# A change to a kernel

A Trainium2 kernel in Tile. Each change is traced through the code before it is run; then its result is given, and at the end why.

## The inputs

The reference program's inputs, by name, type and shape:

~~~text
L0_attn_x: float32 [16, 256, 128]
L0_attn_in_proj_w: float32 [512, 128]
L0_attn_conv_w: float32 [256, 1, 4]
L0_attn_conv_b: float32 [256]
L0_attn_x_proj_w: float32 [40, 256]
L0_attn_dt_proj_w: float32 [256, 8]
L0_attn_dt_proj_b: float32 [256]
L0_attn_A_log: float32 [256, 16]
L0_attn_D: float32 [256]
L0_attn_out_proj_w: float32 [128, 256]
L0_attn_ln1_g: float32 [128]
L0_attn_ln1_b: float32 [128]
L0_attn_ln2_g: float32 [128]
L0_attn_ln2_b: float32 [128]
L0_attn_ffn_w1: float32 [512, 128]
L0_attn_ffn_b1: float32 [512]
L0_attn_ffn_w2: float32 [128, 512]
L0_attn_ffn_b2: float32 [128]
L0_ffn_Wg: float32 [8, 128, 512]
L0_ffn_Wu: float32 [8, 128, 512]
L0_ffn_Wd: float32 [8, 512, 128]
~~~

## The kernel

This version passes the check below.

~~~python
from contextlib import ExitStack
import concourse.bass as bass
import concourse.tile as tile
from concourse import mybir
from concourse.masks import make_identity
from concourse._compat import with_exitstack
FP = mybir.dt.float32
AF = mybir.ActivationFunctionType
ALU = mybir.AluOpType
P = 128
L = 256
DM = 128
NH = 2
NS = 16
DTR = 8
KC = 4
TB = 512
NSEQ = TB // L
NTT = TB // P
NE = 8
NF = 4
NC = 2
NU = NS // NC * NH
UPE = NU // NE
LAG = 3
EPS = 1e-5
@with_exitstack
def kernel_body(
    ctx: ExitStack,
    tc: tile.TileContext,
    x: bass.AP,
    in_wT: bass.AP,
    conv_w: bass.AP,
    conv_b: bass.AP,
    xp_wT: bass.AP,
    dt_wT: bass.AP,
    dt_b: bass.AP,
    A_log: bass.AP,
    D: bass.AP,
    out_wT: bass.AP,
    g1: bass.AP,
    b1: bass.AP,
    g2: bass.AP,
    b2: bass.AP,
    w1T: bass.AP,
    fb1: bass.AP,
    w2T: bass.AP,
    fb2: bass.AP,
    Wg: bass.AP,
    Wu: bass.AP,
    Wd: bass.AP,
    out: bass.AP,
):
    nc = tc.nc
    NG = x.shape[0] // TB
    xg = x.rearrange("(g c p) d -> g p c d", p=P, c=NTT)
    og = out.rearrange("(g c p) d -> g p c d", p=P, c=NTT)
    const = ctx.enter_context(tc.tile_pool(name="const", bufs=1))
    act = ctx.enter_context(tc.tile_pool(name="act", bufs=2))
    scan = ctx.enter_context(tc.tile_pool(name="scan", bufs=2))
    small = ctx.enter_context(tc.tile_pool(name="small", bufs=4))
    dram = ctx.enter_context(tc.tile_pool(name="dram", bufs=2, space=bass.MemoryType.DRAM))
    ps = ctx.enter_context(tc.tile_pool(name="ps", bufs=5, space=bass.MemoryType.PSUM))
    ps_acc = ctx.enter_context(tc.tile_pool(name="ps_acc", bufs=1, space=bass.MemoryType.PSUM))
    def psum(name):
        return ps.tile([P, TB], FP, tag="ps", name=name)
    def tmp(name):
        return act.tile([P, TB], FP, tag="tmp", bufs=10, name=name)
    def load(name, shape, src):
        t = const.tile(shape, FP, tag=name, name=name)
        nc.scalar.dma_start(out=t, in_=src)
        return t
    def column(name, src, n):
        return load(name, [P, n], src.rearrange("(n p) -> p n", p=P))
    x_tiles = {}
    def load_x(g):
        x_tiles[g] = act.tile([P, NTT, DM], FP, tag="xt", bufs=3, name=f"xt{g}")
        nc.sync.dma_start(out=x_tiles[g], in_=xg[g])
    load_x(0)
    g1_sb = column("g1", g1, 1)
    b1_sb = column("b1", b1, 1)
    inw = load("inw", [P, 2 * NH * P], in_wT)
    cw = load("cw", [P, NH, KC], conv_w.rearrange("(h p) k -> p h k", p=P))
    cb = column("cb", conv_b, NH)
    xpw = load("xpw", [P, NH, DTR + 2 * NS], xp_wT.rearrange("(h p) r -> p h r", p=P))
    dtw = load("dtw", [DTR, NH * P], dt_wT)
    dtb = column("dtb", dt_b, NH)
    A_sb = load("A", [P, NH, NS], A_log.rearrange("(h p) n -> p h n", p=P))
    D_sb = column("D", D, NH)
    outw = load("outw", [P, NH, DM], out_wT.rearrange("(h p) d -> p h d", p=P))
    g2_sb = column("g2", g2, 1)
    b2_sb = column("b2", b2, 1)
    w1 = load("w1", [P, NF * P], w1T)
    fb1_sb = column("fb1", fb1, NF)
    w2 = load("w2", [P, NF, DM], w2T.rearrange("(f p) d -> p f d", p=P))
    fb2_bc = load("fb2", [P, DM], fb2.partition_broadcast(P))
    wg = const.tile([P, NE, NF * P], FP, tag="wg", name="wg")
    wu = const.tile([P, NE, NF * P], FP, tag="wu", name="wu")
    wd = const.tile([P, NE, NF, DM], FP, tag="wd", name="wd")
    def load_expert(e):
        nc.sync.dma_start(out=wg[:, e, :], in_=Wg[e])
        nc.sync.dma_start(out=wu[:, e, :], in_=Wu[e])
        nc.sync.dma_start(out=wd[:, e], in_=Wd[e].rearrange("(f p) d -> p f d", p=P))
    ident = const.tile([P, P], FP, tag="ident", name="ident")
    make_identity(nc, ident)
    mhalf = const.tile([P, NTT], FP, tag="mhalf", name="mhalf")
    nc.gpsimd.memset(mhalf, -0.5)
    nc.scalar.activation(A_sb, A_sb, AF.Exp)
    nc.vector.tensor_scalar(A_sb, A_sb, -1.0, None, ALU.mult)
    nc.vector.tensor_scalar(cw, cw, 0.5, None, ALU.mult)
    nc.vector.tensor_scalar(cb, cb, 0.5, None, ALU.mult)
    def layernorm(src, dst, name):
        st = small.tile([P, NTT, 6], FP, tag="st", name=f"st_{name}")
        mv = small.tile([P, NTT, 2], FP, tag="mv", name=f"mv_{name}")
        for c in range(NTT):
            nc.vector.bn_stats(st[:, c, :], src[:, c, :])
        for c in range(NTT):
            nc.vector.bn_aggr(mv[:, c, :], st[:, c, :])
        ve = small.tile([P, NTT], FP, tag="ve", name=f"ve_{name}")
        nc.vector.tensor_scalar(ve, mv[:, :, 1], EPS, None, ALU.add)
        rs = small.tile([P, NTT], FP, tag="rs", name=f"rs_{name}")
        nc.gpsimd.tensor_tensor(rs, ve, mhalf, ALU.pow)
        for c in range(NTT):
            nc.vector.tensor_scalar(
                dst[:, c, :], src[:, c, :], mv[:, c, 0:1], rs[:, c : c + 1], ALU.subtract, ALU.mult
            )
    def transpose(src, name):
        pt = psum(name)
        for c in range(NTT):
            nc.tensor.transpose(pt[:, bass.ts(c, P)], src[:, c, :], ident)
        return pt
    def as4(t):
        return t.rearrange("p (c d) -> p c d", d=DM)
    state = {}
    def stage_a(g):
        xt = x_tiles[g]
        xh = tmp(f"xh{g}")
        layernorm(xt, as4(xh), f"a{g}")
        pt = transpose(as4(xh), f"pxn{g}")
        xn = tmp(f"xn{g}")
        nc.scalar.activation(xn, pt, AF.Identity, bias=b1_sb[:, 0:1], scale=g1_sb[:, 0:1])
        yield
        xpad = act.tile([P, NH, NSEQ, L + KC - 1], FP, tag="xpad", bufs=1, name=f"xpad{g}")
        nc.gpsimd.memset(xpad[:, :, :, 0 : KC - 1], 0.0)
        xc = act.tile([P, NH, TB], FP, tag="xc", name=f"xc{g}")
        zg = act.tile([P, NH, TB], FP, tag="zg", name=f"zg{g}")
        for h in range(NH):
            pi = psum(f"pi{g}_{h}")
            nc.tensor.matmul(pi, lhsT=inw[:, bass.ts(h, P)], rhs=xn, start=True, stop=True)
            nc.scalar.copy(xpad[:, h, :, KC - 1 :], pi.rearrange("p (b l) -> p b l", b=NSEQ))
            hc = tmp(f"hc{g}_{h}")
            hv = hc.rearrange("p (b l) -> p b l", b=NSEQ)
            nc.vector.tensor_scalar(
                hv, xpad[:, h, :, 0:L], cw[:, h, 0:1], cb[:, h : h + 1], ALU.mult, ALU.add
            )
            for k in range(1, KC):
                nc.vector.scalar_tensor_tensor(
                    hv, xpad[:, h, :, k : k + L], cw[:, h, k : k + 1], hv, ALU.mult, ALU.add
                )
            th = tmp(f"th{g}_{h}")
            nc.scalar.activation(th, hc, AF.Tanh)
            nc.vector.scalar_tensor_tensor(xc[:, h, :], th, 1.0, hc, ALU.add, ALU.mult)
        for h in range(NH):
            pz = psum(f"pz{g}_{h}")
            nc.tensor.matmul(pz, lhsT=inw[:, bass.ts(NH + h, P)], rhs=xn, start=True, stop=True)
            tz = tmp(f"tz{g}_{h}")
            nc.scalar.activation(tz, pz, AF.Tanh, scale=0.5)
            nc.vector.scalar_tensor_tensor(zg[:, h, :], tz, 1.0, pz, ALU.add, ALU.mult)
        yield
        pd = psum(f"pd{g}")
        R = DTR + 2 * NS
        for h in range(NH):
            nc.tensor.matmul(pd[0:R, :], lhsT=xpw[:, h, :], rhs=xc[:, h, :], start=(h == 0), stop=(h == NH - 1))
        dbc = act.tile([R, TB], FP, tag="dbc", bufs=1, name=f"dbc{g}")
        nc.scalar.copy(dbc, pd[0:R, :])
        bc = dram.tile([2 * NS, TB], FP, tag="bc", name=f"bc{g}")
        nc.sync.dma_start(out=bc, in_=dbc[DTR:R, :])
        dt = act.tile([P, NH, TB], FP, tag="dt", name=f"dt{g}")
        u = act.tile([P, NH, TB], FP, tag="u", name=f"u{g}")
        ee = act.tile([P, NH, TB], FP, tag="ee", bufs=1, name=f"ee{g}")
        for h in range(NH):
            pv = psum(f"pv{g}_{h}")
            nc.tensor.matmul(pv, lhsT=dtw[:, bass.ts(h, P)], rhs=dbc[0:DTR, :], start=True, stop=True)
            nc.scalar.activation(ee[:, h, :], pv, AF.Abs, bias=dtb[:, h : h + 1])
            nc.scalar.activation(dt[:, h, :], pv, AF.Relu, bias=dtb[:, h : h + 1])
            nc.scalar.activation(ee[:, h, :], ee[:, h, :], AF.Exp, scale=-1.0)
            ww = tmp(f"ww{g}_{h}")
            nc.vector.tensor_scalar(ww, ee[:, h, :], 1.0, 1.0, ALU.add, ALU.subtract)
            nc.vector.tensor_sub(ww, ee[:, h, :], ww)
            nc.vector.tensor_add(dt[:, h, :], dt[:, h, :], ww)
        nc.scalar.activation(ee, ee, AF.Ln, bias=1.0)
        nc.vector.tensor_add(dt, dt, ee)
        nc.vector.tensor_mul(u, dt, xc)
        state[g] = dict(xc=xc, zg=zg, dt=dt, u=u, bc=bc)
    def unit_front(g, i):
        s = state[g]
        n0, h = (i // NH) * NC, i % NH
        if h == 0:
            for what, r0 in (("B", n0), ("C", NS + n0)):
                t = scan.tile([P, NC, TB], FP, tag=what, name=f"{what}{g}_{i}")
                nc.sync.dma_start(out=t, in_=s["bc"][r0 : r0 + NC, :].partition_broadcast(P))
                s[what, n0] = t
        dA = scan.tile([P, NC, TB], FP, tag="dA", name=f"dA{g}_{i}")
        for j in range(NC):
            nc.scalar.activation(dA[:, j, :], s["dt"][:, h, :], AF.Exp, scale=A_sb[:, h, n0 + j : n0 + j + 1])
        nc.gpsimd.memset(dA.rearrange("p n (b l) -> p (n b) l", l=L)[:, :, 0:1], 0.0)
        dBx = scan.tile([P, NC, TB], FP, tag="dBx", bufs=3, name=f"dBx{g}_{i}")
        nc.gpsimd.tensor_tensor(
            dBx, s["B", n0], s["u"][:, h : h + 1, :].to_broadcast([P, NC, TB]), ALU.mult
        )
        s["dA", i], s["dBx", i] = dA, dBx
    def unit_back(g, i):
        s = state[g]
        n0, h = (i // NH) * NC, i % NH
        dA, dBx = s.pop(("dA", i)), s.pop(("dBx", i))
        if n0 == 0:
            s["y", h] = ps_acc.tile([P, TB], FP, tag=f"y{h}", name=f"y{g}_{h}")
        hs = dBx.rearrange("p n t -> p (n t)")
        nc.vector.tensor_tensor_scan(hs, dA.rearrange("p n t -> p (n t)"), hs, 0.0, ALU.mult, ALU.add)
        nc.vector.tensor_mul(dBx, dBx, s["C", n0])
        for j in range(NC):
            nc.tensor.matmul(
                s["y", h], lhsT=ident, rhs=dBx[:, j, :], start=(n0 + j == 0), stop=(n0 + j == NS - 1)
            )
    def stage_c(g):
        s = state[g]
        xt = x_tiles[g]
        yt = act.tile([P, NH, TB], FP, tag="yt", bufs=1, name=f"yt{g}")
        for h in range(NH):
            nc.vector.scalar_tensor_tensor(
                yt[:, h, :], s["xc"][:, h, :], D_sb[:, h : h + 1], s["y", h], ALU.mult, ALU.add
            )
            nc.gpsimd.tensor_tensor(yt[:, h, :], yt[:, h, :], s["zg"][:, h, :], ALU.mult)
        po = psum(f"po{g}")
        for c in range(NTT):
            for h in range(NH):
                nc.tensor.matmul(
                    po[:, bass.ts(c, P)], lhsT=yt[:, h, bass.ts(c, P)], rhs=outw[:, h, :],
                    start=(h == 0), stop=(h == NH - 1),
                )
        x1 = tmp(f"x1{g}")
        xtf = xt.rearrange("p c d -> p (c d)")
        nc.vector.scalar_tensor_tensor(x1, po, 0.5, xtf, ALU.mult, ALU.add)
        yield
        xh = tmp(f"x1h{g}")
        layernorm(as4(x1), as4(xh), f"b{g}")
        pt = transpose(as4(xh), f"ph{g}")
        h2 = tmp(f"h2{g}")
        nc.scalar.activation(h2, pt, AF.Identity, bias=b2_sb[:, 0:1], scale=g2_sb[:, 0:1])
        res = tmp(f"res{g}")
        nc.gpsimd.tensor_tensor(res, x1, xtf, ALU.add)
        nc.gpsimd.tensor_tensor(
            as4(res), as4(res), fb2_bc[:, :].unsqueeze(1).to_broadcast([P, NTT, DM]), ALU.add
        )
        r = act.tile([P, NF, TB], FP, tag="r", bufs=1, name=f"r{g}")
        for f in range(NF):
            pf = psum(f"pf{g}_{f}")
            nc.tensor.matmul(pf, lhsT=w1[:, bass.ts(f, P)], rhs=h2, start=True, stop=True)
            nc.scalar.activation(r[:, f, :], pf, AF.Relu, bias=fb1_sb[:, f : f + 1])
        yield
        po = psum(f"pff{g}")
        for c in range(NTT):
            for f in range(NF):
                nc.tensor.matmul(
                    po[:, bass.ts(c, P)], lhsT=r[:, f, bass.ts(c, P)], rhs=w2[:, f, :],
                    start=(f == 0), stop=(f == NF - 1),
                )
        nc.vector.tensor_add(res, po, res)
        x2 = act.tile([P, NTT, DM], FP, tag="x2", name=f"x2{g}")
        layernorm(as4(res), x2, f"c{g}")
        pt = transpose(x2, f"px2{g}")
        x2T = act.tile([P, TB], FP, tag="x2T", name=f"x2T{g}")
        nc.scalar.copy(x2T, pt)
        state[g] = dict(x2=x2, x2T=x2T)
    def expert(g, e):
        s = state[g]
        if e == 0:
            s["acc"] = ps_acc.tile([P, TB], FP, tag="acc", name=f"acc{g}")
        hT = [None] * NF
        def up(f):
            pg = psum(f"pg{g}_{e}_{f}")
            nc.tensor.matmul(pg, lhsT=wg[:, e, bass.ts(f, P)], rhs=s["x2T"], start=True, stop=True)
            pu = psum(f"pu{g}_{e}_{f}")
            nc.tensor.matmul(pu, lhsT=wu[:, e, bass.ts(f, P)], rhs=s["x2T"], start=True, stop=True)
            th = act.tile([P, TB], FP, tag="eth", name=f"eth{g}_{e}_{f}")
            nc.scalar.activation(th, pg, AF.Tanh, scale=0.5)
            hT[f] = act.tile([P, TB], FP, tag="hT", bufs=4, name=f"hT{g}_{e}_{f}")
            nc.vector.scalar_tensor_tensor(hT[f], th, 1.0, pg, ALU.add, ALU.mult)
            nc.vector.tensor_mul(hT[f], hT[f], pu)
        def down(f):
            nc.tensor.matmul(
                s["acc"], lhsT=wd[:, e, f, :], rhs=hT[f],
                start=(e == 0 and f == 0), stop=(e == NE - 1 and f == NF - 1),
            )
        up(0)
        for f in range(1, NF):
            up(f)
            down(f - 1)
        down(NF - 1)
    def stage_e(g):
        s = state.pop(g)
        ao = tmp(f"ao{g}")
        nc.scalar.mul(ao, s["acc"], 0.5)
        pt = transpose(as4(ao), f"pao{g}")
        y = tmp(f"fin{g}")
        nc.vector.tensor_add(y, pt, s["x2"].rearrange("p c d -> p (c d)"))
        ot = act.tile([P, NTT, DM], FP, tag="ot", name=f"ot{g}")
        layernorm(as4(y), ot, f"e{g}")
        nc.sync.dma_start(out=og[g], in_=ot)
    for _ in stage_a(0):
        pass
    unit_front(0, 0)
    ahead = iter(())
    behind = iter(())
    for slot in range((NG + 1) * NE + LAG):
        g, i = divmod(slot, NE)
        if g < NG:
            if i == 0:
                behind = stage_c(g - 1) if g > 0 else iter(())
            if i == LAG:
                ahead = stage_a(g + 1) if g + 1 < NG else iter(())
            if i == LAG - 1 and g + 1 < NG:
                load_x(g + 1)
        elif i == 0 and g == NG:
            behind = stage_c(g - 1)
        for k in range(i * UPE, (i + 1) * UPE):
            if g < NG:
                if k + 1 < NU:
                    unit_front(g, k + 1)
                elif g + 1 < NG:
                    for _ in ahead:
                        pass
                    unit_front(g + 1, 0)
                unit_back(g, k)
        if slot < NE:
            load_expert(slot)
        next(behind, None)
        next(ahead, None)
        m, e = divmod(slot - NE - LAG, NE)
        if 0 <= m < NG:
            expert(m, e)
            if e == NE - 1:
                stage_e(m)
def kernel(**inputs):
    import numpy as _np
    import concourse.bacc as _bacc
    import concourse.tile as _tile
    from concourse import mybir as _mybir
    from concourse.bass_utils import run_bass_kernel_spmd as _run
    a = {k: _np.asarray(v) for k, v in inputs.items()}
    B, S, H = a["L0_attn_x"].shape
    arrays = {
        "x": a["L0_attn_x"].reshape(B * S, H),
        "in_wT": a["L0_attn_in_proj_w"].T,
        "conv_w": a["L0_attn_conv_w"][:, 0, :],
        "conv_b": a["L0_attn_conv_b"],
        "xp_wT": a["L0_attn_x_proj_w"].T,
        "dt_wT": a["L0_attn_dt_proj_w"].T,
        "dt_b": a["L0_attn_dt_proj_b"],
        "A_log": a["L0_attn_A_log"],
        "D": a["L0_attn_D"],
        "out_wT": a["L0_attn_out_proj_w"].T,
        "g1": a["L0_attn_ln1_g"],
        "b1": a["L0_attn_ln1_b"],
        "g2": a["L0_attn_ln2_g"],
        "b2": a["L0_attn_ln2_b"],
        "w1T": a["L0_attn_ffn_w1"].T,
        "fb1": a["L0_attn_ffn_b1"],
        "w2T": a["L0_attn_ffn_w2"].T,
        "fb2": a["L0_attn_ffn_b2"],
        "Wg": a["L0_ffn_Wg"],
        "Wu": a["L0_ffn_Wu"],
        "Wd": a["L0_ffn_Wd"],
    }
    arrays = {f"in_{k}_dram": _np.ascontiguousarray(v) for k, v in arrays.items()}
    nc = _bacc.Bacc("TRN2", target_bir_lowering=False, num_devices=1)
    args = [
        nc.dram_tensor(k, v.shape, _mybir.dt.from_np(v.dtype), kind="ExternalInput").ap()
        for k, v in arrays.items()
    ]
    args.append(nc.dram_tensor("out_0_dram", (B * S, H), FP, kind="ExternalOutput").ap())
    with _tile.TileContext(nc) as tc:
        kernel_body(tc, *args)
    r = _run(nc, [arrays], core_ids=[0])
    return _np.asarray(r.results[0]["out_0_dram"]).reshape(B, S, H)
~~~

## The check

Each version is built for the chip and then run in the instruction-level simulator with its race detector on. The run must end, and the outputs must be finite and agree with the reference within bounds. A version can fail by a data race, a semaphore race, a deadlock, NaN or inf, wrong values, a read of memory that it has not written, or a refusal by the build. The simulator fills memory that was never written with NaN and refuses most reads of bytes that still belong to an earlier tile. Tile gives a tile its slot at its first write; tiles of one tag take their slots in the order in which the code first writes them, while other ready work may be reordered; a deadlock over slots is found when the kernel is built.

## Change 1, to the kernel above

~~~diff
--- before.py
+++ after.py
@@ -20,10 +20,16 @@
 NE = 8
 NF = 4
 NC = 2
-NU = NS // NC * NH
-UPE = NU // NE
-LAG = 3
+NK = NH * NS
+NJ = NE * NF
+AHEAD = 2
+LAG_Y = 2
+LAG_D = 2
+FETCH = 4
+START_A = 15
 EPS = 1e-5
+FAR = 3e38
+SLOW = 1e-30
 @with_exitstack
 def kernel_body(
     ctx: ExitStack,
@@ -57,15 +63,14 @@
     og = out.rearrange("(g c p) d -> g p c d", p=P, c=NTT)
     const = ctx.enter_context(tc.tile_pool(name="const", bufs=1))
     act = ctx.enter_context(tc.tile_pool(name="act", bufs=2))
-    scan = ctx.enter_context(tc.tile_pool(name="scan", bufs=2))
+    scan = ctx.enter_context(tc.tile_pool(name="scan", bufs=3))
     small = ctx.enter_context(tc.tile_pool(name="small", bufs=4))
     dram = ctx.enter_context(tc.tile_pool(name="dram", bufs=2, space=bass.MemoryType.DRAM))
-    ps = ctx.enter_context(tc.tile_pool(name="ps", bufs=5, space=bass.MemoryType.PSUM))
-    ps_acc = ctx.enter_context(tc.tile_pool(name="ps_acc", bufs=1, space=bass.MemoryType.PSUM))
-    def psum(name):
-        return ps.tile([P, TB], FP, tag="ps", name=name)
-    def tmp(name):
-        return act.tile([P, TB], FP, tag="tmp", bufs=10, name=name)
+    ps = ctx.enter_context(tc.tile_pool(name="ps", bufs=1, space=bass.MemoryType.PSUM))
+    def bank(tag, name, bufs=1):
+        return ps.tile([P, TB], FP, tag=tag, bufs=bufs, name=name)
+    def wide(tag, name, bufs):
+        return act.tile([P, TB], FP, tag=tag, bufs=bufs, name=name)
     def load(name, shape, src):
         t = const.tile(shape, FP, tag=name, name=name)
         nc.scalar.dma_start(out=t, in_=src)
@@ -76,6 +81,7 @@
     def load_x(g):
         x_tiles[g] = act.tile([P, NTT, DM], FP, tag="xt", bufs=3, name=f"xt{g}")
         nc.sync.dma_start(out=x_tiles[g], in_=xg[g])
+    ctx.enter_context(tc.manual_schedule())
     load_x(0)
     g1_sb = column("g1", g1, 1)
     b1_sb = column("b1", b1, 1)
@@ -106,10 +112,12 @@
     mhalf = const.tile([P, NTT], FP, tag="mhalf", name="mhalf")
     nc.gpsimd.memset(mhalf, -0.5)
     nc.scalar.activation(A_sb, A_sb, AF.Exp)
-    nc.vector.tensor_scalar(A_sb, A_sb, -1.0, None, ALU.mult)
+    nc.vector.tensor_scalar(A_sb, A_sb, SLOW, -1.0, ALU.max, ALU.mult)
     nc.vector.tensor_scalar(cw, cw, 0.5, None, ALU.mult)
     nc.vector.tensor_scalar(cb, cb, 0.5, None, ALU.mult)
-    def layernorm(src, dst, name):
+    def as4(t):
+        return t.rearrange("p (c d) -> p c d", d=DM)
+    def norm_stats(src, name):
         st = small.tile([P, NTT, 6], FP, tag="st", name=f"st_{name}")
         mv = small.tile([P, NTT, 2], FP, tag="mv", name=f"mv_{name}")
         for c in range(NTT):
@@ -120,227 +128,358 @@
         nc.vector.tensor_scalar(ve, mv[:, :, 1], EPS, None, ALU.add)
         rs = small.tile([P, NTT], FP, tag="rs", name=f"rs_{name}")
         nc.gpsimd.tensor_tensor(rs, ve, mhalf, ALU.pow)
-        for c in range(NTT):
-            nc.vector.tensor_scalar(
-                dst[:, c, :], src[:, c, :], mv[:, c, 0:1], rs[:, c : c + 1], ALU.subtract, ALU.mult
+        return mv, rs
+    def norm_shift(stats, name):
+        mv, rs = stats
+        nb = small.tile([P, NTT], FP, tag="nb", name=f"nb_{name}")
+        nc.vector.scalar_tensor_tensor(nb, mv[:, :, 0], -1.0, rs, ALU.mult, ALU.mult)
+        return rs, nb
+    def norm_apply(src, dst, scale):
+        rs, nb = scale
+        for c in range(NTT):
+            nc.scalar.activation(
+                dst[:, c, :], src[:, c, :], AF.Identity, bias=nb[:, c : c + 1], scale=rs[:, c : c + 1]
             )
     def transpose(src, name):
-        pt = psum(name)
+        pt = bank("pm", name)
         for c in range(NTT):
             nc.tensor.transpose(pt[:, bass.ts(c, P)], src[:, c, :], ident)
         return pt
-    def as4(t):
-        return t.rearrange("p (c d) -> p c d", d=DM)
     state = {}
     def stage_a(g):
         xt = x_tiles[g]
-        xh = tmp(f"xh{g}")
-        layernorm(xt, as4(xh), f"a{g}")
+        s = state[g] = {}
+        yield
+        stats = norm_stats(xt, f"a{g}")
+        yield
+        yield
+        scale = norm_shift(stats, f"a{g}")
+        yield
+        xh = wide("xh", f"xh{g}", 2)
+        norm_apply(xt, as4(xh), scale)
+        yield
         pt = transpose(as4(xh), f"pxn{g}")
-        xn = tmp(f"xn{g}")
+        yield
+        xn = wide("xn", f"xn{g}", 1)
         nc.scalar.activation(xn, pt, AF.Identity, bias=b1_sb[:, 0:1], scale=g1_sb[:, 0:1])
         yield
-        xpad = act.tile([P, NH, NSEQ, L + KC - 1], FP, tag="xpad", bufs=1, name=f"xpad{g}")
-        nc.gpsimd.memset(xpad[:, :, :, 0 : KC - 1], 0.0)
-        xc = act.tile([P, NH, TB], FP, tag="xc", name=f"xc{g}")
-        zg = act.tile([P, NH, TB], FP, tag="zg", name=f"zg{g}")
+        xc = s["xc"] = act.tile([P, NH, TB], FP, tag="xc", name=f"xc{g}")
+        pi = bank("pm", f"pi{g}_0")
+        nc.tensor.matmul(pi, lhsT=inw[:, 0:P], rhs=xn, start=True, stop=True)
+        yield
         for h in range(NH):
-            pi = psum(f"pi{g}_{h}")
-            nc.tensor.matmul(pi, lhsT=inw[:, bass.ts(h, P)], rhs=xn, start=True, stop=True)
-            nc.scalar.copy(xpad[:, h, :, KC - 1 :], pi.rearrange("p (b l) -> p b l", b=NSEQ))
-            hc = tmp(f"hc{g}_{h}")
+            hc = wide("hc", f"hc{g}_{h}", 1)
+            nc.scalar.activation(
+                hc, pi, AF.Identity, bias=cb[:, h : h + 1], scale=cw[:, h, KC - 1 : KC]
+            )
+            yield
             hv = hc.rearrange("p (b l) -> p b l", b=NSEQ)
-            nc.vector.tensor_scalar(
-                hv, xpad[:, h, :, 0:L], cw[:, h, 0:1], cb[:, h : h + 1], ALU.mult, ALU.add
-            )
+            pv = pi.rearrange("p (b l) -> p b l", b=NSEQ)
             for k in range(1, KC):
                 nc.vector.scalar_tensor_tensor(
-                    hv, xpad[:, h, :, k : k + L], cw[:, h, k : k + 1], hv, ALU.mult, ALU.add
+                    hv[:, :, k:], pv[:, :, : L - k], cw[:, h, KC - 1 - k : KC - k], hv[:, :, k:],
+                    ALU.mult, ALU.add,
                 )
-            th = tmp(f"th{g}_{h}")
-            nc.scalar.activation(th, hc, AF.Tanh)
-            nc.vector.scalar_tensor_tensor(xc[:, h, :], th, 1.0, hc, ALU.add, ALU.mult)
-        for h in range(NH):
-            pz = psum(f"pz{g}_{h}")
-            nc.tensor.matmul(pz, lhsT=inw[:, bass.ts(NH + h, P)], rhs=xn, start=True, stop=True)
-            tz = tmp(f"tz{g}_{h}")
-            nc.scalar.activation(tz, pz, AF.Tanh, scale=0.5)
-            nc.vector.scalar_tensor_tensor(zg[:, h, :], tz, 1.0, pz, ALU.add, ALU.mult)
-        yield
-        pd = psum(f"pd{g}")
+            yield
+            nc.scalar.activation(pi, hc, AF.Tanh)
+            yield
+            nc.vector.scalar_tensor_tensor(xc[:, h, :], pi, 1.0, hc, ALU.add, ALU.mult)
+            if h == 0:
+                pi = bank("pm", f"pi{g}_1")
+                nc.tensor.matmul(pi, lhsT=inw[:, P : 2 * P], rhs=xn, start=True, stop=True)
+                yield
         R = DTR + 2 * NS
+        pd = bank("pm", f"pd{g}")
         for h in range(NH):
             nc.tensor.matmul(pd[0:R, :], lhsT=xpw[:, h, :], rhs=xc[:, h, :], start=(h == 0), stop=(h == NH - 1))
+        yield
         dbc = act.tile([R, TB], FP, tag="dbc", bufs=1, name=f"dbc{g}")
         nc.scalar.copy(dbc, pd[0:R, :])
-        bc = dram.tile([2 * NS, TB], FP, tag="bc", name=f"bc{g}")
-        nc.sync.dma_start(out=bc, in_=dbc[DTR:R, :])
-        dt = act.tile([P, NH, TB], FP, tag="dt", name=f"dt{g}")
-        u = act.tile([P, NH, TB], FP, tag="u", name=f"u{g}")
-        ee = act.tile([P, NH, TB], FP, tag="ee", bufs=1, name=f"ee{g}")
+        bc = s["bc"] = dram.tile([2 * NS, TB], FP, tag="bc", name=f"bc{g}")
+        nc.scalar.dma_start(out=bc, in_=dbc[DTR:R, :])
+        yield
+        dt = s["dt"] = act.tile([P, NH, TB], FP, tag="dt", name=f"dt{g}")
+        u = s["u"] = act.tile([P, NH, TB], FP, tag="u", name=f"u{g}")
         for h in range(NH):
-            pv = psum(f"pv{g}_{h}")
+            pv = bank("pm", f"pv{g}_{h}")
             nc.tensor.matmul(pv, lhsT=dtw[:, bass.ts(h, P)], rhs=dbc[0:DTR, :], start=True, stop=True)
-            nc.scalar.activation(ee[:, h, :], pv, AF.Abs, bias=dtb[:, h : h + 1])
-            nc.scalar.activation(dt[:, h, :], pv, AF.Relu, bias=dtb[:, h : h + 1])
-            nc.scalar.activation(ee[:, h, :], ee[:, h, :], AF.Exp, scale=-1.0)
-            ww = tmp(f"ww{g}_{h}")
-            nc.vector.tensor_scalar(ww, ee[:, h, :], 1.0, 1.0, ALU.add, ALU.subtract)
-            nc.vector.tensor_sub(ww, ee[:, h, :], ww)
-            nc.vector.tensor_add(dt[:, h, :], dt[:, h, :], ww)
-        nc.scalar.activation(ee, ee, AF.Ln, bias=1.0)
-        nc.vector.tensor_add(dt, dt, ee)
-        nc.vector.tensor_mul(u, dt, xc)
-        state[g] = dict(xc=xc, zg=zg, dt=dt, u=u, bc=bc)
-    def unit_front(g, i):
-        s = state[g]
-        n0, h = (i // NH) * NC, i % NH
+            yield
+            nc.scalar.activation(dt[:, h, :], pv, AF.Identity, bias=dtb[:, h : h + 1])
+            if h == 0:
+                yield
+        nc.scalar.activation(dt, dt, AF.Softplus)
+        yield
+        for h in range(NH):
+            nc.gpsimd.tensor_tensor(u[:, h, :], dt[:, h, :], xc[:, h, :], ALU.mult)
+        nc.gpsimd.memset(dt.rearrange("p h (b l) -> p (h b) l", l=L)[:, :, 0:1], FAR)
+        s["ready"] = True
+        zg = s["zg"] = act.tile([P, NH, TB], FP, tag="zg", name=f"zg{g}")
+        for h in range(NH):
+            pz = bank("pm", f"pz{g}_{h}")
+            for c in range(NTT):
+                nc.tensor.matmul(
+                    pz[:, bass.ts(c, P)], lhsT=xn[:, bass.ts(c, P)], rhs=inw[:, bass.ts(NH + h, P)],
+                    start=True, stop=True,
+                )
+            yield
+            tz = wide("tz", f"tz{g}_{h}", 1)
+            nc.scalar.activation(tz, pz, AF.Tanh, scale=0.5)
+            yield
+            nc.vector.scalar_tensor_tensor(zg[:, h, :], tz, 1.0, pz, ALU.add, ALU.mult)
+        yield
+    def fetch(g, k):
+        s = state[g]
+        n0 = k % NS
+        for what, r0 in (("B", n0), ("C", NS + n0)):
+            t = scan.tile([P, NC, TB], FP, tag=what, bufs=3, name=f"{what}{g}_{k}")
+            nc.sync.dma_start(out=t, in_=s["bc"][r0 : r0 + NC, :].partition_broadcast(P))
+            s[what, k // NC] = t
+    def front(g, k):
+        s = state[g]
+        h, n = divmod(k, NS)
+        dA = bank("dA", f"dA{g}_{k}", 2)
+        nc.scalar.activation(dA, s["dt"][:, h, :], AF.Exp, scale=A_sb[:, h, n : n + 1])
+        dBx = scan.tile([P, TB], FP, tag="dBx", bufs=4, name=f"dBx{g}_{k}")
+        nc.gpsimd.tensor_tensor(dBx, s["B", k // NC][:, k % NC, :], s["u"][:, h, :], ALU.mult)
+        s["front", k] = dA, dBx
+    def back(g, k):
+        s = state[g]
+        dA, dBx = s.pop(("front", k))
+        nc.vector.tensor_tensor_scan(dA, dA, dBx, 0.0, ALU.mult, ALU.add)
+        hC = scan.tile([P, TB], FP, tag="hC", bufs=4, name=f"hC{g}_{k}")
+        nc.vector.tensor_mul(hC, dA, s["C", k // NC][:, k % NC, :])
+        s["hC", k] = hC
+    def add_transposed(y, src, first, last):
+        for c in range(NTT):
+            nc.tensor.matmul(
+                y[:, bass.ts(c, P)], lhsT=src[:, bass.ts(c, P)], rhs=ident, is_transpose=True,
+                start=first and c == 0, stop=last and c == NTT - 1, skip_group_check=True,
+            )
+    def skip(g, h):
+        s = state[g]
+        t = s["skip", h] = wide("skip", f"skip{g}_{h}", 1)
+        nc.scalar.activation(t, s["xc"][:, h, :], AF.Copy, scale=D_sb[:, h : h + 1])
+    def sum_states(g, k):
+        s = state[g]
+        h, n = divmod(k, NS)
+        if n == 0:
+            s["y", h] = bank("y", f"y{g}_{h}")
+            add_transposed(s["y", h], s.pop(("skip", h)), True, False)
+        add_transposed(s["y", h], s.pop(("hC", k)), False, n == NS - 1)
+    def gate(g, h):
+        s = state[g]
+        yz = s["yz", h] = wide("yz", f"yz{g}_{h}", 2)
+        nc.vector.tensor_mul(yz, s.pop(("y", h)), s["zg"][:, h, :])
+    def stage_y(g, h):
+        s = state[g]
+        yield
+        pt = transpose(as4(s.pop(("yz", h))), f"pyt{g}_{h}")
+        yield
         if h == 0:
-            for what, r0 in (("B", n0), ("C", NS + n0)):
-                t = scan.tile([P, NC, TB], FP, tag=what, name=f"{what}{g}_{i}")
-                nc.sync.dma_start(out=t, in_=s["bc"][r0 : r0 + NC, :].partition_broadcast(P))
-                s[what, n0] = t
-        dA = scan.tile([P, NC, TB], FP, tag="dA", name=f"dA{g}_{i}")
-        for j in range(NC):
-            nc.scalar.activation(dA[:, j, :], s["dt"][:, h, :], AF.Exp, scale=A_sb[:, h, n0 + j : n0 + j + 1])
-        nc.gpsimd.memset(dA.rearrange("p n (b l) -> p (n b) l", l=L)[:, :, 0:1], 0.0)
-        dBx = scan.tile([P, NC, TB], FP, tag="dBx", bufs=3, name=f"dBx{g}_{i}")
-        nc.gpsimd.tensor_tensor(
-            dBx, s["B", n0], s["u"][:, h : h + 1, :].to_broadcast([P, NC, TB]), ALU.mult
-        )
-        s["dA", i], s["dBx", i] = dA, dBx
-    def unit_back(g, i):
-        s = state[g]
-        n0, h = (i // NH) * NC, i % NH
-        dA, dBx = s.pop(("dA", i)), s.pop(("dBx", i))
-        if n0 == 0:
-            s["y", h] = ps_acc.tile([P, TB], FP, tag=f"y{h}", name=f"y{g}_{h}")
-        hs = dBx.rearrange("p n t -> p (n t)")
-        nc.vector.tensor_tensor_scan(hs, dA.rearrange("p n t -> p (n t)"), hs, 0.0, ALU.mult, ALU.add)
-        nc.vector.tensor_mul(dBx, dBx, s["C", n0])
-        for j in range(NC):
-            nc.tensor.matmul(
-                s["y", h], lhsT=ident, rhs=dBx[:, j, :], start=(n0 + j == 0), stop=(n0 + j == NS - 1)
-            )
+            s["yt"] = act.tile([P, NH, TB], FP, tag="yt", bufs=1, name=f"yt{g}")
+        nc.scalar.copy(s["yt"][:, h, :], pt)
+        yield
     def stage_c(g):
         s = state[g]
         xt = x_tiles[g]
-        yt = act.tile([P, NH, TB], FP, tag="yt", bufs=1, name=f"yt{g}")
-        for h in range(NH):
-            nc.vector.scalar_tensor_tensor(
-                yt[:, h, :], s["xc"][:, h, :], D_sb[:, h : h + 1], s["y", h], ALU.mult, ALU.add
-            )
-            nc.gpsimd.tensor_tensor(yt[:, h, :], yt[:, h, :], s["zg"][:, h, :], ALU.mult)
-        po = psum(f"po{g}")
+        xtf = xt.rearrange("p c d -> p (c d)")
+        yield from stage_y(g, 1)
+        po = bank("pm", f"po{g}")
         for c in range(NTT):
             for h in range(NH):
                 nc.tensor.matmul(
-                    po[:, bass.ts(c, P)], lhsT=yt[:, h, bass.ts(c, P)], rhs=outw[:, h, :],
+                    po[:, bass.ts(c, P)], lhsT=s["yt"][:, h, bass.ts(c, P)], rhs=outw[:, h, :],
                     start=(h == 0), stop=(h == NH - 1),
                 )
-        x1 = tmp(f"x1{g}")
-        xtf = xt.rearrange("p c d -> p (c d)")
+        yield
+        yield
+        x1 = wide("x1", f"x1{g}", 1)
         nc.vector.scalar_tensor_tensor(x1, po, 0.5, xtf, ALU.mult, ALU.add)
-        yield
-        xh = tmp(f"x1h{g}")
-        layernorm(as4(x1), as4(xh), f"b{g}")
-        pt = transpose(as4(xh), f"ph{g}")
-        h2 = tmp(f"h2{g}")
-        nc.scalar.activation(h2, pt, AF.Identity, bias=b2_sb[:, 0:1], scale=g2_sb[:, 0:1])
-        res = tmp(f"res{g}")
+        stats = norm_stats(as4(x1), f"b{g}")
+        res = wide("res", f"res{g}", 1)
         nc.gpsimd.tensor_tensor(res, x1, xtf, ALU.add)
+        yield
+        yield
+        scale = norm_shift(stats, f"b{g}")
         nc.gpsimd.tensor_tensor(
             as4(res), as4(res), fb2_bc[:, :].unsqueeze(1).to_broadcast([P, NTT, DM]), ALU.add
         )
+        yield
+        xh = wide("xh", f"x1h{g}", 2)
+        norm_apply(as4(x1), as4(xh), scale)
+        yield
+        pt = transpose(as4(xh), f"ph{g}")
+        yield
+        h2 = wide("h2", f"h2{g}", 1)
+        nc.scalar.activation(h2, pt, AF.Identity, bias=b2_sb[:, 0:1], scale=g2_sb[:, 0:1])
+        yield
         r = act.tile([P, NF, TB], FP, tag="r", bufs=1, name=f"r{g}")
         for f in range(NF):
-            pf = psum(f"pf{g}_{f}")
+            pf = bank("pm", f"pf{g}_{f}")
             nc.tensor.matmul(pf, lhsT=w1[:, bass.ts(f, P)], rhs=h2, start=True, stop=True)
+            yield
             nc.scalar.activation(r[:, f, :], pf, AF.Relu, bias=fb1_sb[:, f : f + 1])
-        yield
-        po = psum(f"pff{g}")
+            yield
+        po = bank("pm", f"pff{g}")
         for c in range(NTT):
             for f in range(NF):
                 nc.tensor.matmul(
                     po[:, bass.ts(c, P)], lhsT=r[:, f, bass.ts(c, P)], rhs=w2[:, f, :],
                     start=(f == 0), stop=(f == NF - 1),
                 )
+            if c % 2 == 1:
+                yield
+                yield
         nc.vector.tensor_add(res, po, res)
+        stats = norm_stats(as4(res), f"c{g}")
+        yield
+        yield
+        scale = norm_shift(stats, f"c{g}")
+        yield
         x2 = act.tile([P, NTT, DM], FP, tag="x2", name=f"x2{g}")
-        layernorm(as4(res), x2, f"c{g}")
+        norm_apply(as4(res), x2, scale)
+        yield
         pt = transpose(x2, f"px2{g}")
-        x2T = act.tile([P, TB], FP, tag="x2T", name=f"x2T{g}")
+        yield
+        x2T = wide("x2T", f"x2T{g}", 2)
         nc.scalar.copy(x2T, pt)
         state[g] = dict(x2=x2, x2T=x2T)
-    def expert(g, e):
-        s = state[g]
-        if e == 0:
-            s["acc"] = ps_acc.tile([P, TB], FP, tag="acc", name=f"acc{g}")
-        hT = [None] * NF
-        def up(f):
-            pg = psum(f"pg{g}_{e}_{f}")
-            nc.tensor.matmul(pg, lhsT=wg[:, e, bass.ts(f, P)], rhs=s["x2T"], start=True, stop=True)
-            pu = psum(f"pu{g}_{e}_{f}")
-            nc.tensor.matmul(pu, lhsT=wu[:, e, bass.ts(f, P)], rhs=s["x2T"], start=True, stop=True)
-            th = act.tile([P, TB], FP, tag="eth", name=f"eth{g}_{e}_{f}")
-            nc.scalar.activation(th, pg, AF.Tanh, scale=0.5)
-            hT[f] = act.tile([P, TB], FP, tag="hT", bufs=4, name=f"hT{g}_{e}_{f}")
-            nc.vector.scalar_tensor_tensor(hT[f], th, 1.0, pg, ALU.add, ALU.mult)
-            nc.vector.tensor_mul(hT[f], hT[f], pu)
-        def down(f):
-            nc.tensor.matmul(
-                s["acc"], lhsT=wd[:, e, f, :], rhs=hT[f],
-                start=(e == 0 and f == 0), stop=(e == NE - 1 and f == NF - 1),
-            )
-        up(0)
-        for f in range(1, NF):
-            up(f)
-            down(f - 1)
-        down(NF - 1)
+        yield
+    def up(g, j):
+        s = state[g]
+        e, f = divmod(j, NF)
+        pg = bank("pe", f"pg{g}_{j}", 3)
+        nc.tensor.matmul(pg, lhsT=wg[:, e, bass.ts(f, P)], rhs=s["x2T"], start=True, stop=True)
+        pu = bank("pe", f"pu{g}_{j}", 3)
+        nc.tensor.matmul(pu, lhsT=wu[:, e, bass.ts(f, P)], rhs=s["x2T"], start=True, stop=True)
+        th = wide("eth", f"eth{g}_{j}", 2)
+        nc.scalar.activation(th, pg, AF.Tanh, scale=0.5)
+        us = wide("us", f"us{g}_{j}", 3)
+        nc.scalar.copy(us, pu)
+        s["up", j] = pg, th, us
+    def half_gate(g, j):
+        s = state[g]
+        pg, th, us = s.pop(("up", j))
+        v = wide("v", f"v{g}_{j}", 3)
+        nc.vector.scalar_tensor_tensor(v, th, 1.0, pg, ALU.add, ALU.mult)
+        s["v", j] = v, us
+    def hidden(g, j):
+        s = state[g]
+        v, us = s.pop(("v", j))
+        nc.gpsimd.tensor_tensor(v, v, us, ALU.mult)
+        s["h", j] = v
+    def down(g, j):
+        s = state[g]
+        e, f = divmod(j, NF)
+        if j == 0:
+            s["acc"] = bank("acc", f"acc{g}")
+        nc.tensor.matmul(
+            s["acc"], lhsT=wd[:, e, f, :], rhs=s.pop(("h", j)), start=(j == 0), stop=(j == NJ - 1)
+        )
     def stage_e(g):
         s = state.pop(g)
-        ao = tmp(f"ao{g}")
+        ao = wide("ao", f"ao{g}", 1)
         nc.scalar.mul(ao, s["acc"], 0.5)
+        yield
         pt = transpose(as4(ao), f"pao{g}")
-        y = tmp(f"fin{g}")
+        yield
+        yield
+        y = wide("fin", f"fin{g}", 1)
         nc.vector.tensor_add(y, pt, s["x2"].rearrange("p c d -> p (c d)"))
+        stats = norm_stats(as4(y), f"e{g}")
+        yield
+        yield
+        scale = norm_shift(stats, f"e{g}")
+        yield
         ot = act.tile([P, NTT, DM], FP, tag="ot", name=f"ot{g}")
-        layernorm(as4(y), ot, f"e{g}")
-        nc.sync.dma_start(out=og[g], in_=ot)
-    for _ in stage_a(0):
-        pass
-    unit_front(0, 0)
-    ahead = iter(())
-    behind = iter(())
-    for slot in range((NG + 1) * NE + LAG):
-        g, i = divmod(slot, NE)
-        if g < NG:
-            if i == 0:
-                behind = stage_c(g - 1) if g > 0 else iter(())
-            if i == LAG:
-                ahead = stage_a(g + 1) if g + 1 < NG else iter(())
-            if i == LAG - 1 and g + 1 < NG:
+        norm_apply(as4(y), ot, scale)
+        nc.scalar.dma_start(out=og[g], in_=ot)
+        yield
+    scans = [(g, k) for g in range(NG) for k in range(NK)]
+    todo = []
+    running = []
+    n_exp = 0
+    def start(stage):
+        running.append(stage)
+    def half():
+        for r in list(running):
+            if next(r, running) is running:
+                running.remove(r)
+    start(stage_a(0))
+    while running and "ready" not in state.get(0, {}):
+        half()
+        half()
+    for e in range(NE):
+        load_expert(e)
+    load_x(1)
+    for k in range(0, FETCH, NC):
+        fetch(0, k)
+    for h in range(1):
+        skip(0, 0)
+    for k in range(AHEAD):
+        front(0, k)
+    t = 0
+    experts_of = None
+    j = 0
+    finished = 0
+    waiting = []
+    pending_y = {}
+    while finished < NG or running:
+        in_scan = t < len(scans)
+        if in_scan:
+            g, k = scans[t]
+            if k == 0 and 0 < g and g + 1 < NG:
                 load_x(g + 1)
-        elif i == 0 and g == NG:
-            behind = stage_c(g - 1)
-        for k in range(i * UPE, (i + 1) * UPE):
-            if g < NG:
-                if k + 1 < NU:
-                    unit_front(g, k + 1)
-                elif g + 1 < NG:
-                    for _ in ahead:
-                        pass
-                    unit_front(g + 1, 0)
-                unit_back(g, k)
-        if slot < NE:
-            load_expert(slot)
-        next(behind, None)
-        next(ahead, None)
-        m, e = divmod(slot - NE - LAG, NE)
-        if 0 <= m < NG:
-            expert(m, e)
-            if e == NE - 1:
-                stage_e(m)
+            if k == START_A and g + 1 < NG:
+                start(stage_a(g + 1))
+            t2 = t + FETCH
+            if t2 < len(scans) and t2 % NC == 0:
+                if "bc" not in state.get(scans[t2][0], {}):
+                    raise ValueError("B and C are fetched before they are made")
+                fetch(*scans[t2])
+        half()
+        if experts_of is None and waiting:
+            experts_of, j = waiting.pop(0), 0
+        m = experts_of
+        if m is not None and j < NJ:
+            up(m, j)
+        b = t - LAG_Y - 1
+        if 0 <= b < len(scans) and scans[b][1] % NS == NS - 1:
+            gb, kb = scans[b]
+            gate(gb, kb // NS)
+            start_now = stage_y(gb, 0) if kb // NS == 0 else stage_c(gb)
+            start(start_now)
+            next(start_now)
+        b = t - LAG_Y
+        if 0 <= b < len(scans):
+            sum_states(*scans[b])
+        if m is not None and 0 <= j - 1 < NJ:
+            hidden(m, j - 1)
+        if in_scan:
+            back(g, k)
+            t2 = t + AHEAD
+            if t2 < len(scans):
+                g2_, k2_ = scans[t2]
+                front(g2_, k2_)
+                if k2_ % NS == NS - 1 and t2 + 1 < len(scans):
+                    g3, k3 = scans[t2 + 1]
+                    skip(g3, k3 // NS)
+        if m is not None and j < NJ:
+            half_gate(m, j)
+        if m is not None and 0 <= j - LAG_D < NJ:
+            down(m, j - LAG_D)
+        half()
+        if m is not None:
+            j += 1
+            if j - LAG_D >= NJ:
+                start(stage_e(m))
+                experts_of = None
+                finished += 1
+        for q in range(NG):
+            if "x2T" in state.get(q, {}) and not state[q].get("queued"):
+                state[q]["queued"] = True
+                waiting.append(q)
+        t += 1
 def kernel(**inputs):
     import numpy as _np
     import concourse.bacc as _bacc
~~~

### Trace

**Step 1. Hunks in order.**
- Constants: `NU`, `UPE` and `LAG` go. `NK=32`, `NJ=32`, `AHEAD=2`, `LAG_Y=2`, `LAG_D=2`, `FETCH=4`, `START_A=15`, `FAR` and `SLOW` come.
- Pools: `scan` has bufs 3. PSUM is one pool with the tags `pm`, `dA`, `y`, `pe` and `acc`. SBUF `tmp` is split into named tags.
- `tc.manual_schedule()` is entered before the first load.
- `A_sb` is clamped by `SLOW`. Layernorm is split into three functions, with the apply on ScalarE.
- `stage_a` becomes a finely cut generator. The convolution reads PSUM, `Softplus` is used, and `dt` gets `FAR` at sequence starts.
- Scan units become one state each, with `dA` in PSUM. `y` is summed by accumulating transposes.
- `stage_y` is new. `stage_c` and `stage_e` are cut by yields, the experts into `up`, `half_gate`, `hidden` and `down`.
- The driver is a loop over `t` with two `half()` calls.

**Step 2. PSUM space.** `pm` 1, `dA` 2, `y` 1, `pe` 3 and `acc` 1 make 8 banks of 2 KiB, which is exactly the memory. Only one `pm` bank serves `stage_a`, `stage_y`, `stage_c` and `stage_e`.

**Step 3. Operands.** VectorE may take one tensor from PSUM. The convolution takes `pv` with SBUF `hv`; `xc` takes `pi` with `hc`; the scan takes `dA` with `dBx`; `hC` takes `dA` with C; the gate takes `y` with `zg`; `half_gate` takes `th` with `pg`. Each has one. GpSimd reads `v`, `us`, `u`, B and `dt`, all in SBUF. All PSUM writes are fp32.

**Step 4. Does the scan still restart at each sequence?** `dt` columns 0 and 256 become 3e38 after `u` has read them, both on GpSimd and ordered by the dependency. With A = -1e-30 the argument is -3e8, so exp is 0. With A = -16 the product overflows to -inf, and the Trainium skill (ScalarE: Activation LUTs) gives exp(-Inf) as 0. No NaN arises there.

**Step 5. Accumulation into `y`.** The first transpose, c = 0 of `skip`, has start and clears the bits of the whole bank. c = 1 to 3 then find clear bits and overwrite; later states add. The Trainium skill (PSUM) limits "never accumulates" to 1- and 2-byte transposes and says an fp32 one sets the bits. Layout: `y` holds time on partitions and channels on columns, and `pz` is built the same way from `lhsT=xn[...]`. `stage_y` transposes back. The values agree.

**Step 6. Convolution.** Tap 3 covers all columns. Taps 2, 1 and 0 add `pv[:, :, :L-k]` into `hv[:, :, k:]` for k = 1, 2, 3. That is the causal form without padding.

**Step 7. `stage_a(1)` by hand.** At t = 15, `k == START_A` starts it before the first `half()`. Two resumptions occur per t, called H1 and H2:
- 15H1 state, 15H2 stats, 16H1 nothing, 16H2 shift, 17H1 `xh`.
- 17H2 transpose into `pm`; 18H1 `xn` reads it.
- 18H2 PE writes `pi1_0` into `pm`.
- 19H1 ScalarE writes `hc` from it; 19H2 VectorE does the taps.
- 20H1 ScalarE `activation(pi, hc, AF.Tanh)`; 20H2 VectorE makes `xc`, the last use of `pi1_0`, then PE writes `pi1_1`.
- 22H2 `xc` for h = 1 and `pd`; 23H1 `bc`; 25H2 `ready`; 27H2 `zg` complete.

Fetch for group 1 begins at t = 28, `skip` at t = 29 and `front` at t = 30. Every producer is written before its reader, so the raised ValueError is not met.

**Step 8. `stage_y(0, 0)` by hand.** `b = t - 3` reaches scan 15 at t = 18. The gate is issued and `next(start_now)` stops at the first bare `yield`. `running` is then [stage_a(1), stage_y(0,0)]. At 18H2 stage_a goes first and PE writes `pi1_0`; stage_y follows, and PE transposes into `pyt0_0`, also tag `pm`, bufs 1. At 19H1 stage_a issues `hc` on ScalarE, then stage_y issues `nc.scalar.copy(s["yt"][:, h, :], pt)` on ScalarE.

**Step 9. Can `pyt0_0` obtain its bank?** `pyt0_0` needs the slot of `pi1_0`, freed only after all its accessors, the last being the VectorE `xc` at 20H2. That instruction reads what the 20H1 Tanh writes into `pi`. The Tanh stands behind the `yt` copy of 19H1 in the ScalarE stream. The copy needs the PE transpose into `pyt0_0`. So the chain is: PE transpose waits for VectorE `xc`; `xc` waits for ScalarE Tanh; Tanh stands behind ScalarE copy; copy waits for PE transpose. It is a closed cycle.

**Step 10. Could reordering open it?** If ready work were free to move, Tanh could pass the copy. `ctx.enter_context(tc.manual_schedule())` is entered ahead of all of this; its body is not printed, but the name and the carefully placed yields indicate that each engine keeps the written order. The Trainium skill (PSUM) calls the ScalarE and VectorE queues strict FIFO, so those two queues are not reordered on the chip either. PE is stuck too: its matmuls complete in program order.

**Step 11. Is a shared `pm` always fatal?** No. A simple pair, PE write then a ScalarE read in the next half, survives interleaving, because the earlier stage's read is issued first. The fatal feature is a `pi` tile held over two ScalarE steps, 19H1 and 20H1, with another stage's ScalarE reader between them. This is met for g = 0 whenever NG is at least 2, which `load_x(1)` already presumes.

**Step 12. Remaining places.** `skip`, bufs 1: written before the loop and at t = 13, with the first read at t = 2, so it is free. `dA`, bufs 2: `front(k+2)` follows `back(k)`. `hC`, bufs 4: read two slots later. The `pe` tiles: three, with `pg` held until `half_gate` in the same slot. None of these closes a loop.

**Step 13. Weighing.** Values, operands and space trace clean. The cycle on the one `pm` bank at t = 18 to 20 does not depend on timing, given a kept per-engine order. The forecast is a deadlock, probably reported while the kernel is built. The remaining doubt is whether the manual schedule really keeps that order.

Verdict before the run: it deadlocks (chance of passing: 14 in 100).

### Result

The version deadlocked.

~~~text
DeadlockException: Deadlock detected!
Tile pyt0_0_537 (needed by I-538, InstMatmult from kernel.py::146) is waiting for a slot of tag 'pm' of pool 'ps' (bufs=1); all of that tag's slots are held by pi1_0_535.
Tile dBx0_25_628 (needed by I-629, InstTensorTensor from kernel.py::243) is waiting for a slot of tag 'dBx' of pool 'scan' (bufs=4); all of that tag's slots are held by dBx0_21_555, dBx0_22_574, dBx0_23_590, dBx0_24_609.
Tile C0_26_597 (needed by I-598, InstDMACopy from kernel.py::235) is waiting for a slot of tag 'C' of pool 'scan' (bufs=3); all of that tag's slots are held by C0_20_474, C0_22_512, C0_24_562.
If the tiles on a line above must be live at the same time, raise bufs= for their tag or give some of them another tag.
  line 521, in kernel: with _tile.TileContext(nc) as tc:
~~~

## Trying a fix

Step 9 found this fault. In the message pyt0_0_537, needed by I-538, waits for tag 'pm' (bufs=1), held by pi1_0_535; its dBx and C lines likely follow from that. A repair must give stages that overlap separate banks within the eight.

~~~diff
--- before.py
+++ after.py
@@ -141,6 +141,6 @@
                 dst[:, c, :], src[:, c, :], AF.Identity, bias=nb[:, c : c + 1], scale=rs[:, c : c + 1]
             )
-    def transpose(src, name):
-        pt = bank("pm", name)
+    def transpose(src, name, tag="pm"):
+        pt = bank(tag, name)
         for c in range(NTT):
             nc.tensor.transpose(pt[:, bass.ts(c, P)], src[:, c, :], ident)
@@ -159,5 +159,5 @@
         norm_apply(xt, as4(xh), scale)
         yield
-        pt = transpose(as4(xh), f"pxn{g}")
+        pt = transpose(as4(xh), f"pxn{g}", "pa")
         yield
         xn = wide("xn", f"xn{g}", 1)
@@ -165,5 +165,5 @@
         yield
         xc = s["xc"] = act.tile([P, NH, TB], FP, tag="xc", name=f"xc{g}")
-        pi = bank("pm", f"pi{g}_0")
+        pi = bank("pa", f"pi{g}_0")
         nc.tensor.matmul(pi, lhsT=inw[:, 0:P], rhs=xn, start=True, stop=True)
         yield
@@ -186,9 +186,9 @@
             nc.vector.scalar_tensor_tensor(xc[:, h, :], pi, 1.0, hc, ALU.add, ALU.mult)
             if h == 0:
-                pi = bank("pm", f"pi{g}_1")
+                pi = bank("pa", f"pi{g}_1")
                 nc.tensor.matmul(pi, lhsT=inw[:, P : 2 * P], rhs=xn, start=True, stop=True)
                 yield
         R = DTR + 2 * NS
-        pd = bank("pm", f"pd{g}")
+        pd = bank("pa", f"pd{g}")
         for h in range(NH):
             nc.tensor.matmul(pd[0:R, :], lhsT=xpw[:, h, :], rhs=xc[:, h, :], start=(h == 0), stop=(h == NH - 1))
@@ -202,5 +202,5 @@
         u = s["u"] = act.tile([P, NH, TB], FP, tag="u", name=f"u{g}")
         for h in range(NH):
-            pv = bank("pm", f"pv{g}_{h}")
+            pv = bank("pa", f"pv{g}_{h}")
             nc.tensor.matmul(pv, lhsT=dtw[:, bass.ts(h, P)], rhs=dbc[0:DTR, :], start=True, stop=True)
             yield
@@ -216,5 +216,5 @@
         zg = s["zg"] = act.tile([P, NH, TB], FP, tag="zg", name=f"zg{g}")
         for h in range(NH):
-            pz = bank("pm", f"pz{g}_{h}")
+            pz = bank("pa", f"pz{g}_{h}")
             for c in range(NTT):
                 nc.tensor.matmul(
@@ -349,7 +349,7 @@
         s = state[g]
         e, f = divmod(j, NF)
-        pg = bank("pe", f"pg{g}_{j}", 3)
+        pg = bank("pe", f"pg{g}_{j}", 2)
         nc.tensor.matmul(pg, lhsT=wg[:, e, bass.ts(f, P)], rhs=s["x2T"], start=True, stop=True)
-        pu = bank("pe", f"pu{g}_{j}", 3)
+        pu = bank("pe", f"pu{g}_{j}", 2)
         nc.tensor.matmul(pu, lhsT=wu[:, e, bass.ts(f, P)], rhs=s["x2T"], start=True, stop=True)
         th = wide("eth", f"eth{g}_{j}", 2)
@@ -382,5 +382,5 @@
         nc.scalar.mul(ao, s["acc"], 0.5)
         yield
-        pt = transpose(as4(ao), f"pao{g}")
+        pt = transpose(as4(ao), f"pao{g}", "acc")
         yield
         yield
~~~

`stage_a` gets tag `pa`; `pe` drops to 2, so the total stays 8 banks. Both `pe` tiles are read before the next `up`. `pao` takes the `acc` bank after `ao` has read it, and its last reader is written before the next group's first `down`. `stage_y` and `stage_c` never overlap on `pm`. What the deadlock may have hidden is the values, above all `Softplus` and the accumulating transposes. Chance of passing: 80 in 100.

The patched version produced NaN or inf.

~~~text
NonfiniteError: dt.float32@dt0_178_set:[[1024, 128], [1, 512]]_scaled_and_biased has 256 nonfinite elements, 0.390625%
~~~

### A second try, on top of the first

The first deadlock is gone, and a second fault that it hid now shows. The message names `dt0_178`, scaled and biased, with 256 nonfinite elements. That is 128 partitions times columns 0 and 256, 0.390625% of 128 x 512: the elements that `nc.gpsimd.memset(dt.rearrange(` sets to `FAR`. `front` passes them to Exp with `scale=A_sb`, and 3e38 times any A below about -1.13 overflows fp32 to -inf. The failing scale is likely -2 or lower. Step 4 foresaw the -inf and counted on exp giving 0, but the check refuses it before exp. The line `FAR = 3e38` set it off. A repair through these constants must keep `FAR` times the largest A finite and `FAR` times `SLOW` large enough for exp to reach 0, so both constants must move.

~~~diff
--- before.py
+++ after.py
@@ -29,6 +29,6 @@
 START_A = 15
 EPS = 1e-5
-FAR = 3e38
-SLOW = 1e-30
+FAR = 1e20
+SLOW = 1e-12
 @with_exitstack
 def kernel_body(
~~~

The smallest argument magnitude is 1e20 times 1e-12, or 1e8, so exp is 0 and the scan restarts. Overflow would need A above about 3e18. Raising a rate to 1e-12 leaves exp at 1 in fp32 for ordinary `dt`, so the clamp changes no value. The run had reached `front`, past `Softplus`. Still unproved are the scan in PSUM, the accumulating transposes and the later stages with the new banks. Chance of passing: 85 in 100.

The patched version passed the check.

The run confirms the two patches together: the banks cure the cycle, and the smaller `FAR` keeps the Exp argument finite. The second patch only quiets the check: with exp of -Inf equal to 0, the restart gave the same zero before it. It was not run on a chip. That a repair must give the stages separate banks is more than the runs show. "so both constants must move" depends on the largest rate: if it were 16, as in step 4, `FAR = 1e37` with `SLOW = 1e-30` would also suffice. With 1e20, `SLOW` has to rise: 1e20 times 1e-30 is 1e-10, and exp would be 1 for a rate held at the clamp. That the `pao` move is needed is unproven. The third `pe` buffer is given up, so the two `pe` tiles of each `up` take the banks of the two before them, and one of them waits for the `half_gate` before it. `load_x(1)` still needs NG of at least 2.

## Why change 1 failed

The rule for the deadlock comes from its message and from the written order: with one buffer and a kept per-engine order, the last use of a tile must be written before another stage's tile takes the slot, or neither this last use nor anything that it waits for may stand, on any engine, behind an instruction that needs the later tile. That `manual_schedule` keeps the order is inferred. The passing kernel had five `ps` buffers and no `manual_schedule`.

The rule for the second fault comes from the second run: the scaled and biased input of an activation must be finite for the check, even where exp of it is 0. Before the change, exp saw ordinary `dt`, and `nc.gpsimd.memset(dA.rearrange(` wrote the zeros afterwards. By the Trainium skill (ScalarE: Activation LUTs) exp of -Inf is 0, so a restart through -inf would give the same zero there.

On a chip. The build stops while the instructions are being ordered, so no program exists and nothing reaches a chip.

The trace in hindsight. Steps 8 and 9 decided the deadlock. The recount agrees with them: 8 banks, gate at t = 18, Tanh at 20H1 and `xc` at 20H2. Step 10 rested on the unprinted body of `manual_schedule`; the result supports its reading that the order is kept. Step 4 saw the overflow to -inf and took it as harmless because exp gives 0. The second run shows that the check refuses the -inf itself, so the clean values of step 13 did not hold for `FAR = 3e38`.

To carry over. When interleaved generators share a PSUM tag with one buffer under a manual schedule, list each engine's instructions in written order and check that no writer or reader of a later tile stands on an engine ahead of the last use of the current holder or of an instruction that this last use still needs, directly or through other engines. When a large constant is to drive exp to 0, multiply it by the largest and the smallest scale: for this check the product with the largest scale must stay finite, and exp of the product with the smallest must still be 0.
